# A change to a kernel

A Trainium2 kernel in raw Bass. Each change is traced through the code before it is run; then its result is given, and at the end why.

## The inputs

The reference program's inputs, by name, type and shape:

~~~text
x: float32 [2, 256, 512]
ctx_4096: float32 [2, 512, 512]
L0_attn_Wq: float32 [512, 4096]
L0_attn_bq: float32 [4096]
L0_attn_Wk: float32 [512, 4096]
L0_attn_bk: float32 [4096]
L0_attn_Wv: float32 [512, 4096]
L0_attn_bv: float32 [4096]
L0_attn_Wo: float32 [4096, 512]
L0_attn_bo: float32 [512]
L0_attn_gq: float32 [4096]
L0_attn_gk: float32 [4096]
L0_xattn_x1_scale: float32 [1]
L0_xattn_x1_zp: float32 [1]
L0_xattn_x2_scale: float32 [1]
L0_xattn_x2_zp: float32 [1]
L0_ffn_base_W: float32 [512, 512]
L0_ffn_base_b: float32 [512]
L0_ffn_router_W: float32 [15, 512]
L0_ffn_router_b: float32 [15]
L0_ffn_A: float32 [8, 16, 512]
L0_ffn_B: float32 [8, 512, 16]
L0_ffn_expert_map: int32 [15]
~~~

## The kernel

This version passes the check below. Parts that the changes do not touch are left out, as marked.

~~~python
from contextlib import ExitStack
import concourse.bass as bass
from concourse import mybir
F32 = mybir.dt.float32
F32R = mybir.dt.float32r
BF16 = mybir.dt.bfloat16
I32 = mybir.dt.int32
ALU = mybir.AluOpType
ACT = mybir.ActivationFunctionType
AX = mybir.AxisListType
P = 128
B, S, D = 2, 256, 512
T = B * S
NT = T // P
NC = D // P
SKV = 512
NH, DH = 32, 128
NP = NH // 2
NS = 2 * NH
PW = 2 * DH
INNER = NH * DH
NE, RK, NR = 8, 16, 15
RA = P + NR + 1
EPS_LN, EPS_RMS = 1e-5, 1e-6
ROUND = 12582912.0
WARM_UP = 10
MID = 128.0
QMIN, QMAX = 0.0, 255.0
U1 = 2 * NH
def decoder_layer(nc, x, ctx_t, wk, wq, wv, wo, bk, bq, bv, bo, gk, gq, qscal, ra_w, base_b, router_b, bm_w,
                  expert_map, out):
    st = ExitStack()
    with st:
        def sem(name):
            return st.enter_context(nc.semaphore(name))
        def bank(name, shape, dt=F32):
            return st.enter_context(nc.psum_tensor(name, shape, dt))
        base = (nc.sbuf_base + 63) // 64 * 64
        top = [base]
        def place(name, shape, dt, at=None):
            size = {F32: 4, F32R: 4, BF16: 2, I32: 4}[dt]
            for n in shape[1:]:
                size *= n
            if at is None:
                at = top[0]
                top[0] += (size + 31) // 32 * 32
            return nc.alloc_sbuf_tensor_at(name, shape, dt, offset=at), at
        def here(name, shape, dt, at=None):
            return place(name, shape, dt, at)[0]
        xnt_hi = here("xnt_hi", [P, NC, T], F32R)
        xnt_lo = here("xnt_lo", [P, NC, T], F32R)
        k_all, k_at = place("k_all", [P, NH, T], F32)
        q_all, q_at = place("q_all", [P, NH, T], F32)
# ... lines 54 to 68 left out
        w_lo = here("w_lo", [P, 2, NC * PW], F32R)
        ident = here("ident", [P, P], F32)
        ident_b = here("ident_b", [P, P], BF16)
        ones = here("ones", [P, P], F32)
        bk_c = here("bk_c", [P, NH], F32)
        bq_c = here("bq_c", [P, NH], F32)
# ... lines 75 to 96 left out
        square = here("square", [P, 2, T], F32, pt_at)
        xin = here("xin", [P, NT, D], F32, q_at + (NH - NT) * T * 4)
        KS = T * 4
        x_res = here("x_res", [P, NT, D], F32, k_at)
# ... lines 101 to 141 left out
        hwt_lo = here("hwt_lo", [P, NT, P], F32R, ql_at)
        acc = [bank(f"acc{t}", [P, D]) for t in range(NT)]
        p_v = bank("p_v", [P, 2, PW])
        p_s = bank("p_s", [P, 2, S])
        p_t = bank("p_t", [P, 2, S])
        p_o = bank("p_o", [P, T])
        p_rows = [p_v, p_s, p_t, p_o]
        p_flat = [p_v[:].rearrange("p a b -> p (a b)"), p_s[:].rearrange("p a b -> p (a b)"),
                  p_t[:].rearrange("p a b -> p (a b)"), p_o[:]]
        x_landed = [sem(f"x_landed{t}") for t in range(NT)]
# ... lines 152 to 158 left out
        xt_hi = sem("xt_hi")
        xt_lo = sem("xt_lo")
        w_hi_done = sem("w_hi_done")
        w_lo_dve = sem("w_lo_dve")
# ... lines 163 to 229 left out
        def head(a, h):
            return a[:, bass.ds(h, 1), :].rearrange("p a t -> p (a t)")
        def column(a, h):
            return a[:, bass.ds(h, 1)]
        def parts(n):
            return [w[:, n, 0:NC * DH].rearrange("p (c n) -> p c n", c=NC) for w in (w_hi, w_lo)]
        def pair_parts(n):
            return [w[:, n, :].rearrange("p (c n) -> p c n", c=NC) for w in (w_hi, w_lo)]
        block = st.enter_context(nc.Block())
        @block.sync
        def _(sp):
            for t in range(NT):
                sp.dma_start(xin[:, t, :], x[t]).then_inc(x_landed[t], 16)
            for r in range(4):
                sp.dma_start(raw[:, r, :], wk[r]).then_inc(w_landed[r], 16)
            for dst, src in ((bk_c, bk), (bq_c, bq), (bv_c, bv), (g_c, gk), (gq_c, gq)):
                sp.dma_start(dst[:], src).then_inc(const_landed, 16)
            def load_heads(w, i, before):
                for r in range(4):
                    sp.wait_ge(w_lo_dve, before + 4 * i + r - 3)
                    sp.dma_start(raw[:, r, :], w[bass.ds(4 * i + r, 1)].rearrange("a p n -> (a p) n")
                                 ).then_inc(w_landed[r], 16)
# ... lines 252 to 255 left out
            def load_wv(pair, c, n):
                sp.dma_start(raw[:, n, :], wv[bass.ds(2 * pair + c, 1)].rearrange("a p n -> (a p) n")
                             ).then_inc(w_landed[n], 16)
            def load_wo(h):
                sp.dma_start(raw[:, 1, :], wo[bass.ds(h, 1)].rearrange("a p n -> (a p) n")
                             ).then_inc(w_landed[1], 16)
# ... lines 262 to 264 left out
            def pair_loads(p):
                for j in range(3 if isinstance(p, int) and p == NP - 1 else 4):
                    if isinstance(p, int) and p == 0 and j < 2:
                        sp.wait_ge(w_lo_dve, U1 + 3 + j)
                    else:
                        sp.wait_ge(w_lo_pool, 4 * p + j - 1)
                    if j % 2:
                        load_wo(2 * p + j // 2)
                    else:
                        load_wv(p + 2, j // 2, 0)
            pair_loads(0)
            with sp.Fori(1, 8) as p:
                pair_loads(p)
            sp.wait_ge(scores_ready, 2 * 13)
            sp.dma_start(qs_b[:], qscal.partition_broadcast(P)).then_inc(tail_landed[0], 16)
            half_ctx = B * NC // 2
            sp.dma_start(ctx_f[:, 0:half_ctx, :], ctx_t[:, 0:half_ctx, :]).then_inc(tail_landed[1], 16)
            pair_loads(8)
            sp.dma_start(ctx_f[:, half_ctx:, :], ctx_t[:, half_ctx:, :]).then_inc(tail_landed[1], 16)
            pair_loads(9)
            sp.wait_ge(scores_ready, 2 * 18)
            sp.dma_start(bo_b[:], bo.partition_broadcast(P)).then_inc(tail_landed[3], 16)
            for t in range(NT):
                sp.dma_start(x_res[:, t, :], x[t]).then_inc(tail_landed[3], 16)
            pair_loads(10)
            sp.dma_start(ra_f[:], ra_w).then_inc(tail_landed[2], 16)
            sp.dma_start(bm_f[:], bm_w).then_inc(tail_landed[4], 16)
            sp.dma_start(bb_b[:], base_b.partition_broadcast(P)).then_inc(tail_landed[5], 16)
            sp.dma_start(rb_b[:], router_b.partition_broadcast(P)).then_inc(tail_landed[6], 16)
            sp.dma_start(em_i[:], expert_map.partition_broadcast(P)).then_inc(tail_landed[7], 16)
            for p in range(11, NP - 1):
                pair_loads(p)
            sp.dma_start(wo_last_f[:], wo[NH - 1]).then_inc(tail_landed[8], 16)
            pair_loads(NP - 1)
            for t in range(NT):
                sp.wait_ge(t_out, t + 1)
                sp.dma_start(out[t], xn[:, t, :]).then_inc(stored, 16)
            sp.wait_ge(stored, 16 * NT)
        def column_sums(pe, b):
            pe.wait_ge(t_ctxq, NC * (b + 1))
            if b == 0:
                pe.wait_ge(t_ones, 1)
            for c in range(NC):
                mm = pe.matmul(p_flat[1 + b], ones_b[:], ctx_q[:, b * NC + c, :], start=(c == 0), stop=(c == NC - 1))
            mm.then_inc(t_col, 1)
        def add_column_part(pe, t):
            pe.wait_ge(t_lin, t + 1)
            pe.matmul(acc[t][:], ident[:], corr[:, t // 2, :], start=False, stop=True, skip_group_check=True)
        def transpose_q1(pe, t):
            pe.wait_ge(t_q1, t + 1)
            if t >= 2:
                pe.wait_ge(t_tmp, t - 1)
            for c in range(NC):
                mm = pe.transpose(p_flat[2 + t % 2].bitcast(BF16)[:, c * P:(c + 1) * P],
                                  q1[:, t, c * P:(c + 1) * P], ident_b[:])
            mm.then_inc(t_q1t, 1)
        def quant_product(pe, t):
            pe.wait_ge(t_q1t_out, t + 1)
            for c in range(NC):
                pe.matmul(p_flat[t % 2], q1t[:, t, c, :], ctx_q[:, t // 2 * NC + c, :], start=(c == 0),
                          stop=(c == NC - 1))
            for c in range(NC):
                mm = pe.matmul(p_flat[2 + t % 2][:, 511:512], q1t[:, t, c, :], ones_b[:, 0:1],
                               start=(c == 0), stop=(c == NC - 1))
            mm.then_inc(t_qq, 1)
        def transpose_x3(pe, t):
            pe.wait_ge(t_xn, t + 1)
            for c in range(NC):
                mm = pe.transpose(acc[t][:, c * P:(c + 1) * P], xn[:, t, c * P:(c + 1) * P], ident[:])
            mm.then_inc(t_x3t, 1)
        def low_rank(pe, t):
            pe.wait_ge(t_x3lo, t + 1)
            if t == 0:
                pe.wait_ge(t_lo, 1)
            hi = ra_hi[:].rearrange("p (c n) -> p c n", c=NC)
            lo = ra_lo[:].rearrange("p (c n) -> p c n", c=NC)
            tt = slice(t * P, (t + 1) * P)
            dst = acc[t][:, 0:RA]
            for c in range(NC):
                pe.matmul(dst, xnt_hi[:, c, tt], hi[:, c, :], start=(c == 0), stop=False)
                pe.matmul(dst, xnt_hi[:, c, tt], lo[:, c, :], start=False, stop=False)
                mm = pe.matmul(dst, xnt_lo[:, c, tt], hi[:, c, :], start=False, stop=(c == NC - 1))
            mm.then_inc(t_ra, 1)
        def base_out(pe, t):
            tt = slice(t * P, (t + 1) * P)
            if t == 0:
                pe.wait_ge(w_lo_pool, NS - 1)
                pe.wait_ge(t_tmp, NT)
            for g in range(2):
                hi, lo = pair_parts(g)
                dst = p_flat[t][:, g * PW:(g + 1) * PW]
                for c in range(NC):
                    pe.matmul(dst, xnt_hi[:, c, tt], hi[:, c, :], start=(g == 0 and c == 0), stop=False,
                              skip_group_check=True)
                    pe.matmul(dst, xnt_hi[:, c, tt], lo[:, c, :], start=False, stop=False, skip_group_check=True)
                    pe.matmul(dst, xnt_lo[:, c, tt], hi[:, c, :], start=False, stop=False, skip_group_check=True)
        @block.tensor
        def _(pe):
            pe.wait_ge(consts_made, 1)
            for n in range(WARM_UP):
                pe.matmul(p_flat[3][:, 0:P], ident[:], ones[:], start=True, stop=True)
            for t in range(NT):
                pe.wait_ge(ln_done, t + 1)
                for c in range(NC):
                    mm = pe.transpose(acc[t][:, c * P:(c + 1) * P], xin[:, t, c * P:(c + 1) * P], ident[:])
                mm.then_inc(xt_ready, 1)
            def project(i, r, before):
                u = before + 4 * i + r
                n = r % 2
                pe.wait_ge(w_lo_dve, u + 1)
                if not (isinstance(u, int) and u < 2):
                    pe.wait_ge(squared, u - 1)
                hi, lo = parts(n)
                for c in range(NC):
                    pe.matmul(acc[n][:], hi[:, c, :], xnt_hi[:, c, :], start=(c == 0), stop=False)
                    pe.matmul(acc[n][:], lo[:, c, :], xnt_hi[:, c, :], start=False, stop=False)
                    if not (isinstance(u, int) and u == 0):
                        mm = pe.matmul(acc[n][:], hi[:, c, :], xnt_lo[:, c, :], start=False,
                                       stop=(c == NC - 1))
                if isinstance(u, int) and u == 0:
                    pe.wait_ge(xt_lo, NT)
                    for c in range(NC):
                        mm = pe.matmul(acc[n][:], hi[:, c, :], xnt_lo[:, c, :], start=False,
                                       stop=(c == NC - 1))
                mm.then_inc(proj_ready, 1)
            def sum_squares(sums, dst, n):
                pe.wait_ge(summed, n)
                for t in range(NT):
                    mm = pe.matmul(dst[:, t:t + 1], sums[:, t * P:(t + 1) * P], ones[:, 0:1],
                                   start=True, stop=True)
                mm.then_inc(ssq_ready, 1)
            pe.wait_ge(xt_hi, NT)
            for r in range(4):
                project(0, r, 0)
            with pe.Fori(1, NH // 4) as i:
                for r in range(4):
                    project(i, r, 0)
            project(0, 0, NH)
            project(0, 1, NH)
            sum_squares(acc_k, p_flat[0], NH)
            project(0, 2, NH)
            pe.wait_ge(diag_made, NT)
            pe.matmul(p_flat[1], ones[:], diag[:].rearrange("p t n -> p (t n)"), start=True, stop=True
                      ).then_inc(rkb_ready, 1)
            project(0, 3, NH)
            with pe.Fori(1, NH // 4) as i:
                for r in range(4):
                    project(i, r, NH)
            def scores(h, b):
                s = 2 * h + b
                if b == 0:
                    pe.wait_ge(kq_lo, 2 * h + 2)
                if not (isinstance(s, int) and s == 0):
                    pe.wait_ge(exp_done, 2 * s)
                kb = slice(b * S, (b + 1) * S)
                for a in range(2):
                    qa = slice(b * S + a * P, b * S + (a + 1) * P)
                    pe.matmul(p_s[:, a, :], q_hi[:, qa], k_hi[:, kb], start=True, stop=False)
                    pe.matmul(p_s[:, a, :], q_lo[:, qa], k_hi[:, kb], start=False, stop=False)
                    mm = pe.matmul(p_s[:, a, :], q_hi[:, qa], k_lo[:, kb], start=False, stop=True)
                mm.then_inc(scores_ready, 1)
            def transpose_probs(s, b):
                pe.wait_ge(p_normed, s + 1)
                for m in range(2):
                    for a in range(2):
                        mm = pe.transpose(p_t[:, m, a * P:(a + 1) * P],
                                          probs[:, b, a, m * P:(m + 1) * P], ident[:])
                mm.then_inc(pt_ready, 1)
            def v_tile(pair, t, par, by, split):
                if t == 0:
                    pe.wait_ge(by, split)
                e = 2 * pair + t // 2
                if t % 2 == 0 and not (isinstance(e, int) and e == 0):
                    pe.wait_ge(v_lo_done, e)
                hi, lo = pair_parts(par)
                tt = slice(t * P, (t + 1) * P)
                for c in range(NC):
                    pe.matmul(p_v[:, t % 2, :], xnt_hi[:, c, tt], hi[:, c, :], start=(c == 0), stop=False)
                    pe.matmul(p_v[:, t % 2, :], xnt_hi[:, c, tt], lo[:, c, :], start=False, stop=False)
                    mm = pe.matmul(p_v[:, t % 2, :], xnt_lo[:, c, tt], hi[:, c, :], start=False,
                                   stop=(c == NC - 1))
                if t % 2:
                    mm.then_inc(v_ready, 1)
            def project_out(h, b, first, last):
                if b == 0 or last:
                    pe.wait_ge(o_lo_done, h + 1 + b)
                    if last:
                        pe.wait_ge(t_lo, 3)
                    else:
                        pe.wait_ge(w_lo_pool, 2 * h + 2)
                oh, ol, wh, wl = (o_last_hi, o_last_lo, wo_last_hi, wo_last_lo) if last else (
                    o_hi, o_lo, wo_hi, wo_lo)
                for t in (2 * b, 2 * b + 1):
                    tt = slice(t * P, (t + 1) * P)
                    pe.matmul(acc[t][:], oh[:, tt], wh[:], start=first, stop=False, skip_group_check=True)
                    pe.matmul(acc[t][:], ol[:, tt], wh[:], start=False, stop=False, skip_group_check=True)
                    mm = pe.matmul(acc[t][:], oh[:, tt], wl[:], start=False, stop=last,
                                   skip_group_check=True)
                    if last:
                        mm.then_inc(t_acc, 1)
                if b == 1 and not last:
                    mm.then_inc(wo_used, 1)
            def probs_v(h, hin, b, par, own_bank=False):
                s = 2 * h + b
                pe.wait_ge(pt_lo_done, s + 1)
                for m in range(2):
# ... lines 471 to 473 left out
                    if own_bank:
                        dst = p_flat[0][:, b * S:(b + 1) * S]
                    pe.matmul(dst, vh, pt_hi[:, m, :], start=(m == 0), stop=False)
                    pe.matmul(dst, vl, pt_hi[:, m, :], start=False, stop=False)
                    mm = pe.matmul(dst, vh, pt_lo[:, m, :], start=False, stop=(m == 1))
                mm.then_inc(pv_done, 1)
            def pair(p, par, first=False, last=False):
                for j in range(4):
# ... lines 482 to 484 left out
                    if not (last and j == 3):
                        scores(h + b, 1 - b)
                    transpose_probs(s, b)
                    if not last:
                        if first:
                            v_tile(p + 1, j, 1 - par, w_lo_dve, U1 + 4)
                        else:
                            v_tile(p + 1, j, 1 - par, w_lo_pool, 4 * p - 1)
                    if last:
                        for t in ((0, 1), (), (2,), (3,))[j]:
                            pe.wait_ge(xb_done, t + 1)
                            pe.matmul(acc[t][:], ident[:], x_res[:, t, :], start=False, stop=False,
                                      skip_group_check=True)
                    if not (first and j < 2):
                        project_out(h - 1, b, first=(first and j >= 2), last=False)
                    if j == 0:
                        pe.wait_ge(v_lo_done, 2 * p + 2)
                    probs_v(h, j // 2, b, par, own_bank=(last and j == 3))
            v_tile(0, 0, 0, w_lo_dve, U1 + 2)
            v_tile(0, 1, 0, w_lo_dve, U1 + 2)
            sum_squares(acc_q, p_flat[2], U1)
            scores(0, 0)
            v_tile(0, 2, 0, w_lo_dve, U1 + 2)
            v_tile(0, 3, 0, w_lo_dve, U1 + 2)
            pe.wait_ge(ssq_out, 2)
            pair(0, 0, first=True)
            with pe.Fori(0, (NP - 6) // 2) as i:
                pair(2 * i + 1, 1)
                pair(2 * i + 2, 0)
            for p in range(NP - 5, NP - 1):
                pair(p, p % 2)
            pair(NP - 1, 1, last=True)
            project_out(NH - 1, 0, False, True)
            column_sums(pe, 0)
            column_sums(pe, 1)
            project_out(NH - 1, 1, False, True)
            pe.wait_ge(t_corr, 2)
            add_column_part(pe, 0)
            add_column_part(pe, 1)
            transpose_q1(pe, 0)
            transpose_q1(pe, 1)
            quant_product(pe, 0)
            quant_product(pe, 1)
            add_column_part(pe, 2)
            transpose_q1(pe, 2)
            transpose_q1(pe, 3)
            add_column_part(pe, 3)
            quant_product(pe, 2)
            quant_product(pe, 3)
            transpose_x3(pe, 0)
            transpose_x3(pe, 1)
            low_rank(pe, 0)
            base_out(pe, 0)
            transpose_x3(pe, 2)
            low_rank(pe, 1)
            transpose_x3(pe, 3)
            low_rank(pe, 2)
            low_rank(pe, 3)
            base_out(pe, 1)
            base_out(pe, 2)
            pe.wait_ge(t_hw, 1)
            for t in range(NT):
                mm = pe.transpose(acc[0][:, t * P:(t + 1) * P], hw[:, t, :], ident[:])
            mm.then_inc(t_hwt, 1)
            base_out(pe, 3)
            pe.wait_ge(t_lo, 2)
            pe.wait_ge(t_hwlo, 1)
            for t in range(NT):
                y = p_flat[t]
                pe.matmul(y, hwt_hi[:, t, :], bm_hi[:], start=False, stop=False, skip_group_check=True)
                pe.matmul(y, hwt_lo[:, t, :], bm_hi[:], start=False, stop=False, skip_group_check=True)
                pe.matmul(y, hwt_hi[:, t, :], bm_lo[:], start=False, stop=True, skip_group_check=True
                          ).then_inc(t_y, 1)
        @block.scalar
        def _(act):
            def weights_hi(i, r, before, landed):
                u = before + 4 * i + r
                act.wait_ge(w_landed[r], 16 * (landed + i + 1))
                if not (isinstance(u, int) and u < 2):
                    act.wait_ge(proj_ready, u - 1)
                act.copy(w_hi[:, r % 2, 0:NC * DH], raw[:, r, :]).then_inc(w_hi_done, 1)
            def take(i, r, before, dst, bias):
                u = before + 4 * i + r
                act.wait_ge(proj_ready, u + 1)
                if not (isinstance(u, int) and u < 2):
                    act.wait_ge(summed, u - 1)
                h = 4 * i + r
                act.activation(head(dst, h), acc[r % 2][:], ACT.Identity, bias=column(bias, h))
                act.activation(square[:, r % 2, :], acc[r % 2][:], ACT.Square, bias=column(bias, h)
                               ).then_inc(squared, 1)
            for t in range(NT):
                act.wait_ge(xt_ready, t + 1)
                act.copy(xnt_hi[:, :, t * P:(t + 1) * P], acc[t][:].rearrange("p (c n) -> p c n", c=NC)
                         ).then_inc(xt_hi, 1)
                if t == 0:
                    weights_hi(0, 0, 0, 0)
            weights_hi(0, 1, 0, 0)
            act.wait_ge(const_landed, 16 * 5)
            for r in range(2, 4):
                weights_hi(0, r, 0, 0)
                take(0, r - 2, 0, k_all, bk_c)
            with act.Fori(1, NH // 4) as i:
                for r in range(4):
                    weights_hi(i, r, 0, 0)
                    take(i if r >= 2 else i - 1, (r - 2) % 4, 0, k_all, bk_c)
            for r in range(4):
                weights_hi(0, r, NH, NH // 4)
                if r < 2:
                    take(NH // 4 - 1, r + 2, 0, k_all, bk_c)
                else:
                    take(0, r - 2, NH, q_all, bq_c)
            with act.Fori(1, NH // 4) as i:
                for r in range(4):
                    weights_hi(i, r, NH, NH // 4)
                    take(i if r >= 2 else i - 1, (r - 2) % 4, NH, q_all, bq_c)
            def pair_weights_hi(n, buf, half_, landed):
                act.wait_ge(w_landed[n], 16 * (NH // 2 + landed))
                act.copy(w_hi[:, buf, half_ * 512:(half_ + 1) * 512], raw[:, n, :]).then_inc(w_hi_done, 1)
            def split_k_hi(h):
                act.copy(k_hi[:], head(k_all, h)).then_inc(kq_hi, 1)
            def split_q_hi(h):
                act.copy(q_hi[:], head(q_all, h)).then_inc(kq_hi, 1)
            def v_half_hi(pair, e, par):
                act.wait_ge(v_ready, 2 * pair + e + 1)
                act.copy(v_hi[:, par, 2 * e:2 * e + 2, :], p_v[:]).then_inc(v_hi_done, 1)
            def exps(h, b):
                s = 2 * h + b
                act.wait_ge(nb_done, s + 1)
                for a in range(2):
                    act.activation(probs[:, b, a, :], p_s[:, a, :], ACT.Exp, bias=nbias[:, b, a:a + 1],
                                   scale=rq_t[:, 2 * b + a:2 * b + a + 1], accum_out=rsum[:, b, a:a + 1]
                                   ).then_inc(exp_done, 1)
            act.wait_ge(k_normed, 1)
            split_k_hi(0)
            act.wait_ge(squared, NH + 1)
            split_q_hi(0)
            act.wait_ge(proj_ready, U1 - 1)
            pair_weights_hi(0, 0, 0, 1)
            pair_weights_hi(1, 0, 1, 1)
            take(NH // 4 - 1, 2, NH, q_all, bq_c)
            take(NH // 4 - 1, 3, NH, q_all, bq_c)
            pair_weights_hi(0, 1, 0, 2)
            v_half_hi(0, 0, 0)
            pair_weights_hi(1, 1, 1, 2)
            exps(0, 0)
            v_half_hi(0, 1, 0)
            def column_part(b):
                act.wait_ge(t_col, b + 1)
                act.activation(corr[:, b, :], p_flat[1 + b], ACT.Identity, scale=qc[:, 3:4], bias=qc[:, 6:7]
                               ).then_inc(t_corr, 1)
            def last_out_hi(b):
                act.wait_ge(pv_done, NS - 1 + b)
                cols = slice(b * S, (b + 1) * S)
                act.activation(o_last_hi[:, cols], (p_o[:] if b == 0 else p_flat[0])[:, cols], ACT.Identity,
                               bias=bv_c[:, NH - 1:NH]).then_inc(o_hi_done, 1)
            def pair(p, par, last=False):
                for j in range(4):
                    b = j % 2
                    h = 2 * p + j // 2
                    s = 2 * h + b
                    if b == 0 and not (isinstance(h, int) and h == 0):
                        act.wait_ge(pv_done, 2 * h)
                        act.activation(o_hi[:], p_o[:], ACT.Identity, bias=column(bv_c, h - 1)
                                       ).then_inc(o_hi_done, 1)
                    if b == 0 and not (last and j == 2):
                        act.wait_ge(scores_ready, 2 * h + 2)
                        split_k_hi(h + 1)
                        split_q_hi(h + 1)
                    if last and j == 3:
                        last_out_hi(0)
                    act.wait_ge(pt_ready, s + 1)
                    act.copy(pt_hi[:], p_t[:]).then_inc(pt_hi_done, 1)
                    if not (last and j == 3):
                        exps(h + b, 1 - b)
                    if b == 1 and not last:
                        v_half_hi(p + 1, j // 2, 1 - par)
                    if last and j == 0:
                        act.wait_ge(tail_landed[8], 16)
                        act.copy(wo_last_hi[:], wo_last_f[:]).then_inc(t_hi, 1)
                    if last and j == 3:
                        continue
                    if b == 1:
                        act.wait_ge(w_landed[1], 16 * (NH // 2 + 3 + 2 * p + j // 2))
                        if not (isinstance(h, int) and h == 0):
                            act.wait_ge(wo_used, h)
                        act.copy(wo_hi[:], raw[:, 1, :]).then_inc(w_hi_done, 1)
                    else:
                        pair_weights_hi(0, par, j // 2, 3 + 2 * p + j // 2)
                    if isinstance(p, int) and p == NP - 3 and j == 1:
                        act.wait_ge(tail_landed[2], 16)
                        act.copy(ra_hi[:], ra_f[:]).then_inc(t_hi, 1)
                    if isinstance(p, int) and p == NP - 3 and j == 3:
                        act.wait_ge(tail_landed[4], 16)
                        act.copy(bm_hi[:], bm_f[:]).then_inc(t_hi, 1)
            pair(0, 0)
            with act.Fori(0, (NP - 6) // 2) as i:
                pair(2 * i + 1, 1)
                pair(2 * i + 2, 0)
            for p in range(NP - 5, NP - 1):
                pair(p, p % 2)
            pair(NP - 1, 1, last=True)
            last_out_hi(1)
            column_part(0)
            column_part(1)
            def linear(t):
                act.wait_ge(t_coef, t // 2 + 1)
                act.activation(xn[:, t, :], acc[t][:], ACT.Identity, scale=cs[:, t:t + 1], bias=cb[:, t:t + 1]
                               ).then_inc(t_lin, 1)
            def q1_out(t):
                act.wait_ge(t_q1t, t + 1)
                act.copy(q1t[:, t, :, :].rearrange("p c n -> p (c n)"), p_flat[2 + t % 2].bitcast(BF16)[:, 0:D]
                         ).then_inc(t_q1t_out, 1)
            def scaled(t):
                act.wait_ge(t_qq, t + 1)
                act.activation(rsd[:, t:t + 1], p_flat[2 + t % 2][:, 511:512], ACT.Copy, scale=qc[:, 5:6]
                               ).then_inc(t_rsd, 1)
                act.wait_ge(t_rsd, t + 1)
                act.activation(xn[:, t, :], p_flat[t % 2], ACT.Identity, scale=qc[:, 2:3], bias=rsd[:, t:t + 1]
                               ).then_inc(t_tmp, 1)
            def normalise(t):
                act.wait_ge(t_coef, 3 + t)
                act.activation(xn[:, t, :], x_res[:, t, :], ACT.Identity, scale=rstd[:, t:t + 1],
                               bias=cb[:, t:t + 1]).then_inc(t_xn, 1)
            def x3_hi(t):
                act.wait_ge(t_x3t, t + 1)
                act.copy(xnt_hi[:, :, t * P:(t + 1) * P], acc[t][:].rearrange("p (c n) -> p c n", c=NC)
                         ).then_inc(t_x3hi, 1)
            for t in (0, 1):
# ... lines 713 to 733 left out
            act.wait_ge(t_hwt, 1)
            act.copy(hwt_hi[:].rearrange("p t n -> p (t n)"), acc[0][:]).then_inc(t_hwhi, 1)
        @block.gpsimd
        def _(pool):
            made = sem("made")
            pool.memset(ident[:], 0.0).then_inc(made, 1)
            pool.memset(mhalf[:], -0.5).then_inc(made, 1)
            pool.memset(ones[:], 1.0).then_inc(made, 1)
            pool.memset(acc_k[:], 0.0).then_inc(made, 1)
            pool.memset(acc_q[:], 0.0).then_inc(made, 1)
            pool.wait_ge(made, 5)
            pool.affine_select(out=ident[:], in_=ident[:], compare_op=ALU.not_equal, fill=1.0, base=0,
                               pattern=[[-1, P]], channel_multiplier=1).then_inc(consts_made, 1)
            for t in range(NT):
# ... lines 748 to 750 left out
            pool.wait_ge(consts_made, 1)
            pool.tensor_copy(ident_b[:], ident[:]).then_inc(consts_made, 1)
            def add_square(i, r, before, sums):
                u = before + 4 * i + r
                pool.wait_ge(squared, u + 1)
                if not (isinstance(u, int) and u == 0):
                    pool.wait_ge(summed, u)
                pool.tensor_tensor(sums[:], sums[:], square[:, r % 2, :], ALU.add).then_inc(summed, 1)
# ... lines 759 to 770 left out
            def chunk_lo(dst, hi, slot, n):
                pool.wait_ge(w_hi_done, U1 + n + 1)
                pool.tensor_tensor(dst, raw[:, slot, :], hi, ALU.subtract).then_inc(w_lo_pool, 1)
            def pair_chunk_lo(buf, half_, slot, n):
                cols = slice(half_ * 512, (half_ + 1) * 512)
                chunk_lo(w_lo[:, buf, cols], w_hi[:, buf, cols], slot, n)
            def split_kq_lo(h):
                pool.wait_ge(kq_hi, 2 * h + 1)
                pool.tensor_tensor(k_lo[:], head(k_all, h), k_hi[:], ALU.subtract).then_inc(kq_lo, 1)
                pool.wait_ge(kq_hi, 2 * h + 2)
                pool.tensor_tensor(q_lo[:], head(q_all, h), q_hi[:], ALU.subtract).then_inc(kq_lo, 1)
# ... lines 782 to 798 left out
                    pool.tensor_tensor(ra_lo[:], ra_f[:], ra_hi[:], ALU.subtract).then_inc(t_lo, 1)
                else:
                    pool.wait_ge(t_hi, 2)
                    pool.tensor_tensor(bm_lo[:], bm_f[:], bm_hi[:], ALU.subtract).then_inc(t_lo, 1)
            def pair(p, par, last=False):
                for j in range(4):
                    h = 2 * p + j // 2
                    if j % 2 == 0 and not (last and j == 2):
                        split_kq_lo(h + 1)
                    if last and j == 3:
                        pool.wait_ge(t_hi, 3)
                        pool.tensor_tensor(wo_last_lo[:], wo_last_f[:], wo_last_hi[:], ALU.subtract
                                           ).then_inc(t_lo, 1)
                    elif j % 2:
                        chunk_lo(wo_lo[:], wo_hi[:], 1, 4 + 4 * p + j)
                    else:
                        pair_chunk_lo(par, j // 2, 0, 4 + 4 * p + j)
                    if isinstance(p, int) and NP - 5 <= p < NP - 1 and j % 2 == 0:
                        prepare(2 * (p - (NP - 5)) + j // 2)
            pair(0, 0)
            with pool.Fori(0, (NP - 6) // 2) as i:
                pair(2 * i + 1, 1)
                pair(2 * i + 2, 0)
            for p in range(NP - 5, NP - 1):
                pair(p, p % 2)
            pair(NP - 1, 1, last=True)
            for g in range(2):
                pool.wait_ge(t_var, g + 1)
                pool.tensor_tensor(rstd[:, 2 * g:2 * g + 2], vare[:, 2 * g:2 * g + 2], mhalf[:, 0:2], ALU.pow
                                   ).then_inc(t_pow, 1)
            for t in range(NT):
                pool.wait_ge(t_var, 3 + t)
                pool.tensor_tensor(rstd[:, t:t + 1], vare[:, t:t + 1], mhalf[:, 0:1], ALU.pow).then_inc(t_pow, 1)
            pool.wait_ge(tail_landed[5], 16)
            for t in range(NT):
                pool.wait_ge(t_xn, t + 1)
                pool.tensor_tensor(x_res[:, t, :], x_res[:, t, :], bb_b[:], ALU.add).then_inc(t_xbb, 1)
        @block.vector
        def _(dve):
            links = 0
            def link(ins):
                nonlocal links
                links += 1
                ins.then_inc(chain, 1)
                dve.wait_ge(chain, links)
            def later(ins):
                nonlocal links
                links += 1
                ins.then_inc(chain, 1)
                return links
            def done(n):
                dve.wait_ge(chain, n)
            def x_stats(t):
                dve.wait_ge(x_landed[t], 16)
                return later(dve.bn_stats(stats[:, t, :], xin[:, t, :]))
            def aggregate(t, n):
                done(n)
                return later(dve.bn_aggr(mv[:, t, :], stats[:, t, :]))
            def x_variance(t, n):
                done(n)
                dve.tensor_scalar(vare[:, t:t + 1], mv[:, t, 1:2], EPS_LN, None, ALU.add).then_inc(ln_var, 1)
            def normalise_x(t):
                dve.wait_ge(gpow, t + 1)
                dve.tensor_scalar(xin[:, t, :], xin[:, t, :], mv[:, t, 0:1], rstd[:, t:t + 1],
                                  ALU.subtract, ALU.mult).then_inc(ln_done, 1)
            st0 = x_stats(0)
            st1 = x_stats(1)
            ag0 = aggregate(0, st0)
            st2 = x_stats(2)
            x_variance(0, ag0)
            ag1 = aggregate(1, st1)
            st3 = x_stats(3)
            x_variance(1, ag1)
            ag2 = aggregate(2, st2)
            normalise_x(0)
            x_variance(2, ag2)
            ag3 = aggregate(3, st3)
            normalise_x(1)
            x_variance(3, ag3)
            normalise_x(2)
            normalise_x(3)
            def weights_lo(i, r, before):
                dve.wait_ge(w_hi_done, before + 4 * i + r + 1)
                n = r % 2
                dve.tensor_tensor(w_lo[:, n, 0:NC * DH], raw[:, r, :], w_hi[:, n, 0:NC * DH], ALU.subtract
                                  ).then_inc(w_lo_dve, 1)
            def norm_k(i, r):
                h = 4 * i + r
                dve.scalar_tensor_tensor(out=head(k_all, h), in0=head(k_all, h), scalar=column(g_c, h),
                                         in1=rkb[:], op0=ALU.mult, op1=ALU.mult).then_inc(k_normed, 1)
            for t in range(NT):
                dve.wait_ge(xt_hi, t + 1)
                tt = slice(t * P, (t + 1) * P)
                dve.tensor_tensor(xnt_lo[:, :, tt], acc[t][:].rearrange("p (c n) -> p c n", c=NC),
                                  xnt_hi[:, :, tt], ALU.subtract).then_inc(xt_lo, 1)
                if t == 0:
                    weights_lo(0, 0, 0)
            for r in range(1, 4):
                weights_lo(0, r, 0)
            dve.wait_ge(const_landed, 16 * 5)
            link(dve.scalar_tensor_tensor(out=g_c[:], in0=g_c[:], scalar=float(DH) ** -0.5, in1=gq_c[:],
                                          op0=ALU.mult, op1=ALU.mult))
            with dve.Fori(1, NH // 4) as i:
                for r in range(4):
                    weights_lo(i, r, 0)
            def mean_squares(src, n):
                dve.wait_ge(ssq_ready, n)
                dve.tensor_scalar(ssq[:], src[:, 0:NT], 1.0 / INNER, EPS_RMS, ALU.mult, ALU.add
                                  ).then_inc(ssq_out, 1)
            for r in range(3):
                weights_lo(0, r, NH)
            mean_squares(p_flat[0], 1)
            dve.wait_ge(rms_pow, 1)
            for t in range(NT):
                dve.tensor_scalar(diag[:, t, :], ident[:], rk_t[:, t:t + 1], None, ALU.mult).then_inc(diag_made, 1)
            weights_lo(0, 3, NH)
            dve.wait_ge(rkb_ready, 1)
            link(dve.tensor_copy(rkb[:], p_flat[1]))
            for r in range(4):
                weights_lo(1, r, NH)
                norm_k(0, r)
                norm_k(1, r)
            with dve.Fori(2, NH // 4) as i:
                for r in range(4):
                    weights_lo(i, r, NH)
                    norm_k(i, r)
            def slot_max(h, b):
                s = 2 * h + b
                dve.wait_ge(scores_ready, s + 1)
                dve.tensor_reduce(nmax[:, b, :], p_s[:], AX.X, ALU.max, negate=True).then_inc(max_done, 1)
                dve.wait_ge(max_done, s + 1)
                dve.tensor_tensor(nbias[:, b, :], nmax[:, b, :], rq_t[:, 2 * b:2 * b + 2], ALU.mult
                                  ).then_inc(nb_done, 1)
            def slot_norm(h, b):
                s = 2 * h + b
                dve.wait_ge(exp_done, 2 * s + 2)
                dve.reciprocal(rinv[:, b, :], rsum[:, b, :]).then_inc(rinv_done, 1)
                dve.wait_ge(rinv_done, s + 1)
                dve.tensor_scalar(probs[:, b, 0, :], probs[:, b, 0, :], rinv[:, b, 0:1], None, ALU.mult)
                dve.tensor_scalar(probs[:, b, 1, :], probs[:, b, 1, :], rinv[:, b, 1:2], None, ALU.mult
                                  ).then_inc(p_normed, 1)
            def v_half_lo(pair, e, par):
                dve.wait_ge(v_hi_done, 2 * pair + e + 1)
                dve.tensor_tensor(v_lo[:, par, 2 * e:2 * e + 2, :], p_v[:], v_hi[:, par, 2 * e:2 * e + 2, :],
                                  ALU.subtract).then_inc(v_lo_done, 1)
            def out_lo(h):
                dve.wait_ge(o_hi_done, h + 1)
                dve.scalar_tensor_tensor(out=o_lo[:], in0=p_o[:], scalar=column(bv_c, h), in1=o_hi[:],
                                         op0=ALU.add, op1=ALU.subtract).then_inc(o_lo_done, 1)
            def first_pairs_lo(n):
                dve.wait_ge(w_hi_done, U1 + n + 1)
                cols = slice(n % 2 * 512, n % 2 * 512 + 512)
                dve.tensor_tensor(w_lo[:, n // 2, cols], raw[:, n % 2, :], w_hi[:, n // 2, cols], ALU.subtract
                                  ).then_inc(w_lo_dve, 1)
            dve.wait_ge(kq_hi, 2)
            dve.tensor_tensor(k_lo[:], k_all[:, 0, :], k_hi[:], ALU.subtract).then_inc(kq_lo, 1)
            dve.tensor_tensor(q_lo[:], q_all[:, 0, :], q_hi[:], ALU.subtract).then_inc(kq_lo, 1)
            first_pairs_lo(0)
            first_pairs_lo(1)
            first_pairs_lo(2)
            v_half_lo(0, 0, 0)
            mean_squares(p_flat[2], 2)
            first_pairs_lo(3)
            dve.wait_ge(rms_pow, 2)
            slot_max(0, 0)
            slot_norm(0, 0)
            v_half_lo(0, 1, 0)
            def last_out_lo(b):
                dve.wait_ge(o_hi_done, NH + b)
                cols = slice(b * S, (b + 1) * S)
                dve.scalar_tensor_tensor(out=o_last_lo[:, cols], in0=(p_o[:] if b == 0 else p_flat[0])[:, cols],
                                         scalar=bv_c[:, NH - 1:NH], in1=o_last_hi[:, cols], op0=ALU.add,
                                         op1=ALU.subtract).then_inc(o_lo_done, 1)
            def quantise_ctx(n, step):
                c = ctx_f[:, n, :]
                if step == 0:
                    dve.tensor_scalar(c, c, qc[:, 1:2], qs_b[:, 3:4], ALU.mult, ALU.add).then_inc(quarter, 1)
                elif step == 1:
                    dve.wait_ge(quarter, 2 * n + 1)
                    dve.tensor_scalar(c, c, QMIN, QMAX, ALU.max, ALU.min).then_inc(quarter, 1)
                else:
                    dve.wait_ge(quarter, 2 * n + 2)
                    dve.tensor_scalar(ctx_q[:, n, :], c, ROUND, ROUND + MID, ALU.add, ALU.subtract
                                      ).then_inc(t_ctxq, 1)
            def pair(p, par, last=False, ctx_from=None):
                for j in range(4):
                    b = j % 2
# ... lines 986 to 1018 left out
            for p in range(NP - 5, NP - 1):
                pair(p, p % 2, ctx_from=2 * (p - (NP - 5)))
            pair(NP - 1, 1, last=True)
            def pair_stats(g):
                for t in (2 * g, 2 * g + 1):
                    dve.wait_ge(t_acc, t + 1)
                    n = later(dve.bn_stats(stats[:, t, :], acc[t][:]))
                return n
            def pair_variance(g, n):
                t0 = 2 * g
                done(n)
                later(dve.bn_aggr(mv[:, t0, :], stats[:, t0, :]))
                done(later(dve.bn_aggr(mv[:, t0 + 1, :], stats[:, t0 + 1, :])))
                dve.tensor_scalar(vare[:, t0:t0 + 2], mv[:, t0:t0 + 2, 1], EPS_LN, None, ALU.add
                                  ).then_inc(t_var, 1)
            def pair_coefficients(g):
                a = slice(2 * g, 2 * g + 2)
                dve.wait_ge(t_pow, g + 1)
                link(dve.tensor_scalar(cs[:, a], rstd[:, a], qc[:, 0:1], None, ALU.mult))
                link(dve.tensor_tensor(cm[:, a], mv[:, a, 0], cs[:, a], ALU.mult))
                dve.tensor_scalar(cb[:, a], cm[:, a], -1.0, qs_b[:, 1:2], ALU.mult, ALU.add).then_inc(t_coef, 1)
# ... lines 1040 to 1052 left out
            def second_sum(t):
                dve.wait_ge(t_tmp, t + 1)
                dve.tensor_tensor(x_res[:, t, :], acc[t][:], xn[:, t, :], ALU.add).then_inc(t_x2, 1)
            def stats3(t):
                dve.wait_ge(t_x2, t + 1)
                return later(dve.bn_stats(stats[:, t, :], x_res[:, t, :]))
            def variance3(t, n):
                done(n)
                link(dve.bn_aggr(mv[:, t, :], stats[:, t, :]))
                dve.tensor_scalar(vare[:, t:t + 1], mv[:, t, 1:2], EPS_LN, None, ALU.add).then_inc(t_var, 1)
            def bias3(t):
                dve.wait_ge(t_pow, 3 + t)
                dve.scalar_tensor_tensor(out=cb[:, t:t + 1], in0=mv[:, t, 0:1], scalar=-1.0,
                                         in1=rstd[:, t:t + 1], op0=ALU.mult, op1=ALU.mult).then_inc(t_coef, 1)
            def x3_lo(t):
                dve.wait_ge(t_x3hi, t + 1)
                tt = slice(t * P, (t + 1) * P)
                dve.tensor_tensor(xnt_lo[:, :, tt], acc[t][:].rearrange("p (c n) -> p c n", c=NC),
                                  xnt_hi[:, :, tt], ALU.subtract).then_inc(t_x3lo, 1)
            n = pair_stats(0)
            last_out_lo(1)
# ... lines 1074 to 1101 left out
            for t in range(NT):
                dve.wait_ge(t_ra, t + 1)
                n = later(dve.tensor_tensor(logit[:, t, :], acc[t][:, P:P + NR], rb_b[:], ALU.add))
            done(n)
            def wide(a):
                return a.unsqueeze(2).to_broadcast([P, NT, NR])
# ... lines 1108 to 1128 left out
            for t in range(NT):
                ins = dve.scalar_tensor_tensor(out=hw[:, t, :].rearrange("p (e r) -> p e r", e=NE),
                                               in0=acc[t][:, 0:P].rearrange("p (e r) -> p e r", e=NE), scalar=2.0,
                                               in1=gate[:, t, :].unsqueeze(2).to_broadcast([P, NE, RK]),
                                               op0=ALU.mult, op1=ALU.mult)
            ins.then_inc(t_hw, 1)
            dve.wait_ge(t_hwhi, 1)
            dve.tensor_tensor(hwt_lo[:].rearrange("p t n -> p (t n)"), acc[0][:],
                              hwt_hi[:].rearrange("p t n -> p (t n)"), ALU.subtract).then_inc(t_hwlo, 1)
            for t in range(NT):
                dve.wait_ge(t_xbb, t + 1)
                dve.wait_ge(t_y, t + 1)
                dve.tensor_tensor(xn[:, t, :], p_flat[t], x_res[:, t, :], ALU.add).then_inc(t_out, 1)
def kernel(**inputs):
    import numpy as np
# ... lines 1144 to 1146 left out
    def per_head(w):
        return np.ascontiguousarray(w.reshape(NC, P, NH, DH).transpose(2, 1, 0, 3)).reshape(NH, P, NC * DH)
    def per_pair(w):
        n = w.shape[1] // PW
        t = w.reshape(2, 2, P, n, PW).transpose(3, 0, 2, 1, 4)
        return np.ascontiguousarray(t).reshape(2 * n, P, 2 * PW)
    def columns(v):
        return np.ascontiguousarray(v.reshape(NH, DH).T)
# ... lines 1155 to 1179 left out
    args = [nc.dram_tensor(k, v.shape, mybir.dt.from_np(v.dtype), kind="ExternalInput").ap()
            for k, v in arrays.items()]
    y = nc.dram_tensor("out_y", (NT, P, D), F32, kind="ExternalOutput").ap()
# ... lines 1183 to 1186 left out
~~~

## The check

Each version is built for the chip and then run in the instruction-level simulator with its race detector on. The run must end, and the outputs must be finite and agree with the reference within bounds. A version can fail by a data race, a semaphore race, a deadlock, NaN or inf, wrong values, a read of memory that it has not written, or a refusal by the build. The simulator fills memory that was never written with NaN and refuses most reads of bytes that still belong to an earlier tile. The race detector takes semaphore waits and drains, with what follows from them, as order. Queue order serves between TensorE's matmuls and transposes, except in the row-tile case below; on another engine it does not order a compute instruction's write after an earlier compute instruction's read, whatever the distance. It also counts as data races, when nothing orders them, two engines on one PSUM bank and 32-partition quadrant, reads included; two matmuls from different row tiles of one tiling mode into one bank and quadrant; and two Pool instructions in which different Q7 cores both read or both write the same 16 partitions, the cores being counted from each operand's start partition. A wait on an engine's compute instruction covers its earlier compute instructions. Most reads of SBUF or PSUM bytes last written under another tensor's name are refused, padding included.

## Change 1, to the kernel above

~~~diff
--- before.py
+++ after.py
@@ -572,12 +572,11 @@
                 act.activation(head(dst, h), acc[r % 2][:], ACT.Identity, bias=column(bias, h))
                 act.activation(square[:, r % 2, :], acc[r % 2][:], ACT.Square, bias=column(bias, h)
                                ).then_inc(squared, 1)
+            weights_hi(0, 0, 0, 0)
             for t in range(NT):
                 act.wait_ge(xt_ready, t + 1)
                 act.copy(xnt_hi[:, :, t * P:(t + 1) * P], acc[t][:].rearrange("p (c n) -> p c n", c=NC)
                          ).then_inc(xt_hi, 1)
-                if t == 0:
-                    weights_hi(0, 0, 0, 0)
             weights_hi(0, 1, 0, 0)
             act.wait_ge(const_landed, 16 * 5)
             for r in range(2, 4):
@@ -886,13 +885,12 @@
                 h = 4 * i + r
                 dve.scalar_tensor_tensor(out=head(k_all, h), in0=head(k_all, h), scalar=column(g_c, h),
                                          in1=rkb[:], op0=ALU.mult, op1=ALU.mult).then_inc(k_normed, 1)
+            weights_lo(0, 0, 0)
             for t in range(NT):
                 dve.wait_ge(xt_hi, t + 1)
                 tt = slice(t * P, (t + 1) * P)
                 dve.tensor_tensor(xnt_lo[:, :, tt], acc[t][:].rearrange("p (c n) -> p c n", c=NC),
                                   xnt_hi[:, :, tt], ALU.subtract).then_inc(xt_lo, 1)
-                if t == 0:
-                    weights_lo(0, 0, 0)
             for r in range(1, 4):
                 weights_lo(0, r, 0)
             dve.wait_ge(const_landed, 16 * 5)
~~~

### Trace

1. Hunks in order.
- Scalar block: `weights_hi(0, 0, 0, 0)` moves from after the t=0 trip of the `xnt_hi` copy loop to before the loop. It touches `raw[:, 0, :]`, `w_hi[:, 0, 0:512]`, `w_landed[0]`, `w_hi_done`; neighbours are `xt_ready`, `xt_hi`, `acc[0..3]`.
- Vector block: `weights_lo(0, 0, 0)` moves from after the t=0 trip of the `xnt_lo` loop to before it. It touches `raw[:, 0, :]`, `w_hi`, `w_lo[:, 0, 0:512]`, `w_hi_done`, `w_lo_dve`; neighbours are `xt_hi`, `xt_lo`, `acc[0..3]`.

2. Scalar hunk: can it block for ever? With u=0 it runs `act.wait_ge(w_landed[r], 16 * (landed + i + 1))`, that is `w_landed[0] >= 16`; the `proj_ready` wait is skipped for u<2. The sync queue issues four `xin` loads and then `raw[:, r, :]` for r=0..3, with no wait before any of them. The 16 arrives without help from another engine. The copy raises `w_hi_done` to 1, as before; the next unit, `weights_hi(0, 1, 0, 0)`, still raises it to 2. The `xt_hi` copies start later, and nothing needed by `w_landed[0]` waits on them. No cycle.

3. Vector hunk: can it block? `dve.wait_ge(w_hi_done, before + 4 * i + r + 1)` asks for 1, which step 2 supplies from ACT with no DVE dependence. It now follows `normalise_x(3)`, so `ln_done` has already been issued to 4, and PE transposes proceed. No deadlock. Its operands are ordered too: `raw[:, 0, :]` landed before ACT's copy, whose increment DVE awaits. `w_lo[:, 0]` has no earlier reader, since the first one is `project(0, 0, 0)`.

4. What did the moved increments carry for their waiters? `w_lo_dve` reaching 1 is awaited by PE in `project(0, 0, 0)`: `pe.wait_ge(w_lo_dve, u + 1)` with u=0, n=0, and by sync for reloading slot 0 in `load_heads` (exact call lines left out; the formula `before + 4 * i + r - 3` gives 1 at i=1, r=0). The sync wait protects `raw[:, 0, :]`, whose readers are ACT's copy and the DVE subtract itself; both remain covered.

5. PE side, u=0. Before the change DVE's queue read: `xnt_lo` t=0, which reads `acc[0]`, then `weights_lo(0,0,0)` with its increment to 1. A wait for 1 covered the earlier read of `acc[0]`. After it, the increment comes first and the read of `acc[0]` later. Is that read still ordered before PE's overwrite of `acc[0]`?

6. PE order by hand: transposes t=0..3 into `acc[0..3]`, each behind `ln_done >= t+1`; then `pe.wait_ge(xt_hi, NT)`, then `project(0, 0, 0)`: `w_lo_dve >= 1`, no `squared` wait because u<2, and `pe.matmul(acc[n][:], hi[:, c, :], xnt_hi[:, c, :], start=(c == 0), stop=False)` with n=0. That is eight matmuls into `acc[0]`, and only afterwards `pe.wait_ge(xt_lo, NT)`.

7. Candidates for an order. `xt_hi >= 4` covers ACT's four copies; ACT waits there on `xt_ready` and `w_landed[0]`, never on `xt_lo`. `ln_done` comes from `normalise_x`, earlier on DVE than the read. `w_lo_dve >= 1` now precedes the read. `xt_lo >= 4` is met only after the writes. DVE's read itself waits only for `xt_hi >= 1` (t=0) and needs 512 columns of `acc[0]`. Nothing joins it to the first eight matmuls. PE may start the write while DVE has yet to read, and the two also meet on one PSUM bank across all four quadrants. The Trainium skill's PSUM page says a TensorE write beside a VectorE access of one bank and quadrant is a collision that hardware does not arbitrate. This is an unordered pair.

8. Other units. For u=1, `w_lo_dve >= 2` comes from `weights_lo(0, 1, 0)`, after the whole `xnt_lo` loop on DVE, so `acc[1]` is covered; PE has by then also passed `xt_lo >= 4`. For u=2, `acc[0]` is rewritten behind `squared >= 1`. ACT's reads of `acc[0]` are covered by `xt_hi >= 4`. `xnt_lo` is read by PE only after `xt_lo >= 4`. The damage is confined to `acc[0]` at u=0.

9. Weighing: no hang, no unwritten read, and no operand altered in kind, since both calls keep their arguments. On a usual schedule DVE's t=0 subtract may finish while ACT copies t=1..3, leaving values right, but that is timing and not order. The detector counts waits, and none separates DVE's read of `acc[0]` from the first projection matmuls. The forecast is a data race on `acc[0]`, between TensorE and VectorE.

Verdict before the run: it fails with a data race (chance of passing: 4 in 100).

### Result

The version failed with a data race.

~~~text
PsumBankConflict: PSUM bank conflict (core 0): PE WRITE(acc0) and the earlier DVE READ(acc0) both use PSUM bank 0, partitions 0-31, and nothing orders them: the earlier instruction is DVE instruction #18 and engine PE is only synchronized with DVE instructions through #17.
Prior Instruction I-3586 : DVE TensorTensor wait:S[xt_hi]>=1 out=[dt.float32r@xnt_lo_50_set:[[2048, 128], [512, 4], [1, 128]]] in=[dt.float32@acc0_set:[[512, 128], [1, 512]], dt.float32r@xnt_hi_49_set:[[2048, 128], [512, 4], [1, 128]]] op=AluOpType.subtract  update:S[xt_lo]++1
Current Instruction I-433 :  PE Matmult wait:S[w_lo_dve]>=1 out=[dt.float32@acc0_set:[[512, 128], [1, 512]]] in=[dt.float32r@xnt_hi_49_set:[[2048, 128], [1, 512]], dt.float32r@w_hi_67_set:[[2048, 128], [1, 128]]] start_tensor_calc=True stop_tensor_calc=False tile_size=(128, 128) tile_position=(0, 0) 
~~~

## Trying a fix

Step 7 found this fault. DVE instruction #18 is the t=0 subtract raising `xt_lo`; #17, through which PE is synchronized, is the moved `weights_lo(0, 0, 0)`. PE must wait for `xt_lo` of 1 before `project(0, 0, 0)`; the wait for 4 may stay late.

~~~diff
--- before.py
+++ after.py
@@ -395,4 +395,5 @@
                 mm.then_inc(ssq_ready, 1)
             pe.wait_ge(xt_hi, NT)
+            pe.wait_ge(xt_lo, 1)
             for r in range(4):
                 project(0, r, 0)
~~~

The first `xt_lo` increment completes DVE's read of `acc[0]`, so the new wait orders that read before the first projection. It adds no cycle: the read needs `xt_hi` of 1 and `w_hi_done` of 1, neither resting on the projections. Later `xt_lo` increments follow the counted one on DVE. `acc[1]` is already behind the wait for 4. The small remaining risk lies in left-out lines, such as the placement of `w_hi`, now written earlier. Chance of passing: 95 in 100.

The patched version passed the check.

The run confirms that one wait for the first `xt_lo` increment orders the bank's use for this check; the patched version was not run on a chip. It cures the fault and adds no more order than needed, since that increment belongs to the read itself. Both moves stay; only the overlap of that read with the first matmuls goes. The wait could also stand inside `project`, for u equal to 0, before its first matmul.

## Why change 1 failed

The check's rule decides: a wait on an engine's compute instruction covers its earlier compute instructions, and two engines on one bank and quadrant conflict unless ordered. Before the change the t=0 subtract stood ahead of `weights_lo`, so PE's wait on `w_lo_dve` covered it.

A chip is exposed too: by the Trainium skill's PSUM page, colliding readers mostly get wrong data. Whether these two overlap in time there was not tested.

The trace in hindsight. Steps 5 to 7 decided it, and they hold; the message names the pair they found.

Step 4 relied partly on left-out calls of `load_heads`, and said so; the verdict does not rest on them. The first run stopped at the race, so it tested the forecast of no deadlock in steps 2 and 3 only up to there. The patched version keeps both moves and ran to its end, which bears that forecast out.

To carry over. When an instruction that increments a semaphore is moved earlier on its engine, list the reads and writes it used to follow, and check whether a waiter on another engine relied on that increment to cover them before an access that conflicts with one of them, through the same bytes or through one PSUM bank and quadrant.
